# A change to a kernel

A Trainium2 kernel in raw Bass. Each change is traced through the code before it is run; then its result is given, and at the end why.

## The inputs

From the reference program:

~~~python
kernel_name = 'mk_prb_d2_jaxref_r4_0341c4'
~~~

The reference program's inputs, by name, type and shape:

~~~text
L0_attn_hidden_states: float32 [1, 4096, 256]
L0_attn_c_attn_w: float32 [256, 768]
L0_attn_c_attn_b: float32 [768]
L0_attn_c_proj_w: float32 [256, 256]
L0_attn_c_proj_b: float32 [256]
L0_ffn_kernel: bfloat16 [256, 256]
L0_ffn_input_scale: float32 [1]
L0_ffn_kernel_scale: float32 [1]
L0_ffn_bias: bfloat16 [256]
L1_attn_Wqkv: float32 [256, 768]
L1_attn_Wproj: float32 [256, 256]
L1_ffn_n1_w: float32 [256]
L1_ffn_n2_w: float32 [256]
L1_ffn_wq: float32 [256, 256]
L1_ffn_wk: float32 [256, 256]
L1_ffn_wv: float32 [256, 256]
L1_ffn_wo: float32 [256, 256]
L1_ffn_qn_w: float32 [16]
L1_ffn_kn_w: float32 [16]
L1_ffn_gate_w: float32 [4, 256]
L1_ffn_e0_up: float32 [512, 256]
L1_ffn_e0_down: float32 [256, 512]
L1_ffn_e1_w1: float32 [512, 256]
L1_ffn_e1_w2: float32 [512, 256]
L1_ffn_e1_down: float32 [256, 512]
L1_ffn_e2_l1: float32 [512, 256]
L1_ffn_e2_l2: float32 [512, 512]
L1_ffn_e2_l3: float32 [512, 512]
L1_ffn_e2_l4: float32 [256, 512]
L1_ffn_e3_down: float32 [256, 256]
L1_ffn_e3_up: float32 [512, 256]
L1_ffn_e3_out: float32 [256, 512]
~~~

## The kernel

This version passes the check below. Parts that the changes do not touch are left out, as marked.

~~~python
from contextlib import ExitStack
import numpy as np
import concourse.bass as bass
from concourse import mybir
F32 = mybir.dt.float32
BF16 = mybir.dt.bfloat16
F16 = mybir.dt.float16
U32 = mybir.dt.uint32
F32R = mybir.dt.float32r
ALU = mybir.AluOpType
ACT = mybir.ActivationFunctionType
AX = mybir.AxisListType
P = 128
TOKENS, DIM = 4096, 256
HEADS, HEAD_DIM = 16, 16
STRIP = 512
STRIPS = TOKENS // STRIP
BLOCKS = STRIP // P
DC = DIM // P
GROUP = 4
GROUPS = HEADS // GROUP
GCOL = 32
# ... lines 23 to 33 left out
LN_EPS = 1e-5
# ... lines 35 to 37 left out
QK = 2 * DIM
# ... lines 39 to 44 left out
        self.engine, self.sem, self.n = engine, sem, 0
    def then(self, instruction):
        instruction.then_inc(self.sem, 1)
        self.n += 1
    def settle(self):
        self.engine.wait_ge(self.sem, self.n)
def rows_of(dram, strip):
    return dram[strip * STRIP:(strip + 1) * STRIP, :].rearrange("(b p) n -> p b n", p=P)
# ... lines 53 to 55 left out
def products(pe, out_ap, left, right, chunks):
    pairs = [(l, r, c) for c in range(chunks) for l, r in ((0, 0), (0, 1), (1, 0))]
    for n, (l, r, c) in enumerate(pairs):
        m = pe.matmul(out_ap, left(l, c), right(r, c), start=(n == 0), stop=(n == len(pairs) - 1))
    return m
def _build(nc, ctx, d, out):
    pe, dve, act, pool, sp = nc.tensor, nc.vector, nc.scalar, nc.gpsimd, nc.sync
    def sem(name):
        return ctx.enter_context(nc.semaphore(name))
    def sbuf(stack, name, shape, dt=F32):
        return stack.enter_context(nc.sbuf_tensor(name, shape, dt))
    def scratch(name, shape, dt=F32):
        return nc.dram_tensor(name, shape, dt).ap()
    base_d = scratch("base_scratch", (TOKENS, DIM))
    x1_d = scratch("x1_scratch", (TOKENS, DIM))
    xn_d = scratch("xn_scratch", (TOKENS, DIM))
    parts_d = [[scratch(f"parts_scratch{a}_{s}", (QK, TOKENS)) for s in range(2)] for a in range(3)]
# ... lines 73 to 76 left out
    psum = ctx.enter_context(nc.psum_tensor("psum", [P, 8, 512], F32))
    ident = sbuf(ctx, "ident", [P, P])
    tri_query = sbuf(ctx, "tri_query", [P, P], BF16)
    consts_in = sem("consts_in")
    chain, pool_chain = Chain(dve, sem("dve_chain")), Chain(pool, sem("pool_chain"))
    w = {}
    def matrix(stack, name, src, n_in, n_out, first=0):
        shape = [P, n_in // P, n_out - first]
        high, low = sbuf(stack, name + "_high", shape, F32R), sbuf(stack, name + "_low", shape, F32R)
        w[name] = (high, low)
        view = src[:, first:n_out].rearrange("(c p) n -> p c n", p=P)
        return [(view[:, c, :], high[:, c, :], low[:, c, :]) for c in range(n_in // P)]
    def stage_end(finals):
        for engine in (pe, dve, act, pool, sp):
            for last_sem, value in finals:
                engine.wait_ge(last_sem, value)
    def newton(ve, rs, t):
        chain.then(dve.tensor_tensor(t, rs, rs, ALU.mult))
        chain.settle()
        chain.then(dve.tensor_tensor(t, t, ve, ALU.mult))
        chain.settle()
        chain.then(dve.tensor_scalar(t, t, -0.5, 1.5, ALU.mult, ALU.add))
        chain.settle()
        return dve.tensor_tensor(rs, rs, t, ALU.mult)
# ... lines 101 to 103 left out
    mask_k2 = sbuf(sparse_early, "mask_k2", [P, 2, 2 * P * STRIDE - STRIP], F16)
    eye2_h = sbuf(sparse_early, "eye2_h", [P, 2, P], F16)
    tri0_q2 = sbuf(sparse_early, "tri0_q2", [P, 2, P], F16)
    tri0_k2 = sbuf(sparse_early, "tri0_k2", [P, 2, P], F16)
    sparse_halves = ((eye2_h, "c_ident_h"), (mask_k2, "c_mask_k"), (tri0_q2, "c_tri0_q"), (tri0_k2, "c_tri0_k"))
    sparse_masks_in = sem("masks_sparse_in")
    SPARSE_MASKS = 16 * (1 + 2 * len(sparse_halves))
    def load_halves(tile, name, loaded):
        for odd in range(2):
# ... lines 113 to 126 stand in the diff
        qk_done, qk_copied, v_done, v_biased = sem("qk0_done"), sem("qk0_copied"), sem("v0_done"), sem("v0_biased")
        parts_turned, part_high_set, part_low_set = sem("parts0_turned"), sem("part0_high_set"), sem("part0_low_set")
        ones_filled, ones_stored = sem("ones_filled"), sem("ones_stored")
        strided_set, strided_stored = sem("strided_set"), sem("strided_stored")
        gemm8_done, y_copied, summed = sem("gemm8_done"), sem("y_copied"), sem("base_summed")
        stage = [sbuf(st1, f"stage1_{i}", [P, 3 * DIM]) for i in range(DC)]
        bqkv = sbuf(st1, "bqkv0", [P, 3 * DIM])
        bqk_t = sbuf(st1, "bqk_t", [P, QK // P])
        bproj = sbuf(st1, "bproj0", [P, DIM])
# ... lines 136 to 142 stand in the diff
        q8_b = sbuf(st1, "q8_b", [P, DC, STRIP])
        q8_c = sbuf(st1, "q8_c", [P, DC, STRIP])
        q8_x = sbuf(st1, "q8_x", [P, DC, STRIP], BF16)
        xns = [sbuf(st1, f"xn_s{i}", [P, BLOCKS, DIM]) for i in range(2)]
        xt = [(sbuf(st1, f"xt_high{i}", [P, DC, STRIP], F32R), sbuf(st1, f"xt_low{i}", [P, DC, STRIP], F32R)) for i in range(2)]
        xqs = [sbuf(st1, f"xq_s{i}", [P, DC, STRIP], BF16) for i in range(2)]
        qkns = [sbuf(st1, f"qkn_s{i}", [P, BLOCKS, QK]) for i in range(2)]
        ves = [sbuf(st1, f"ve_s{i}", [P, BLOCKS, HEADS * GCOL]) for i in range(2)]
# ... lines 151 to 168 stand in the diff
                              (kraw[:], d["L0_ffn_kernel"].rearrange("(c p) n -> p c n", p=P)),
                              (bias8[:], d["L0_ffn_bias"].partition_broadcast(P)),
                              (scales[:, 0:1], d["L0_ffn_input_scale"].partition_broadcast(P)),
                              (scales[:, 1:2], d["L0_ffn_kernel_scale"].partition_broadcast(P))):
                sp.dma_start(tile, src).then_inc(weights_in, 16)
# ... lines 174 to 213 stand in the diff
            for s in range(STRIPS):
                high_low = xt[s % 2]
                pe.wait_ge(xt_split, s + 1)
                for b in range(BLOCKS):
                    tok = slice(b * P, (b + 1) * P)
                    i = BLOCKS * s + b
                    if i >= 2:
                        pe.wait_ge(qk_copied, i - 1)
                    products(pe, psum[:, 4 + i % 2, :], lambda l, c: high_low[l][:, c, tok],
                             lambda r, c: wqkv[r][:, c, 0:QK], DC).then_inc(qk_done, 1)
                    half = b // 2
                    if b % 2 == 0 and s >= 1:
                        pe.wait_ge(y_copied, 2 * (s - 1) + half + 1)
                    m = products(pe, psum[:, 6 + half, b % 2 * DIM:(b % 2 + 1) * DIM], lambda l, c: high_low[l][:, c, tok],
# ... lines 228 to 247 stand in the diff
                    for b in (2 * half, 2 * half + 1):
                        for c in range(DC):
# ... lines 250 to 255 stand in the diff
                act.activation(small[:, 1, :], small[:, 0, :], ACT.Sqrt).then_inc(rooted, 1)
            def high(s):
                act.wait_ge(turned, s + 1)
# ... lines 259 to 265 stand in the diff
                    act.wait_ge(quantised, n)
                act.activation(q8_c[:, :, 0:width], q8_a[:, :, 0:width], ACT.Square).then_inc(squared, 1)
            def square_nans(n, width):
                act.wait_ge(marked, n + 1)
# ... lines 270 to 320 stand in the diff
                chain.then(newton(ve, rs, t))
                chain.settle()
                if s >= 2:
                    dve.wait_ge(turned, s - 1)
                for b in range(BLOCKS):
                    m = dve.tensor_scalar(xn[:, b, :], x[:, b, :], mv[:, b, 0:1], rs[:, b:b + 1], ALU.subtract, ALU.mult)
                    if b < BLOCKS - 1:
                        chain.then(m)
# ... lines 329 to 339 stand in the diff
                chain.settle()
                chain.then(dve.tensor_tensor(a, a, b, ALU.add))
                chain.settle()
                dve.tensor_tensor(a, a, b, ALU.subtract).then_inc(rounded, 1)
            def find_nans(n, width):
                c = q8_c[:, :, 0:width]
                dve.wait_ge(squared, n + 1)
                dve.tensor_scalar(c, c, FP8_FIRST_NAN ** 2, 3e38, ALU.is_ge, ALU.mult).then_inc(marked, 1)
            def write(n, width, out_tile):
                dve.wait_ge(rounded, n + 1)
# ... lines 350 to 362 stand in the diff
                dve.wait_ge(stage_in[c], 16)
                chain.then(dve.tensor_copy(wqkv[0][:, c, :], stage[c][:]))
                chain.settle()
                dve.tensor_tensor(wqkv[1][:, c, :], stage[c][:], wqkv[0][:, c, :].bitcast(F32), ALU.subtract).then_inc(wqkv_split, 1)
            dve.wait_ge(weights_in, 7 * 16)
# ... lines 368 to 380 stand in the diff
                        dve.wait_ge(v_stored[s % 2], 64 * (s // 2))
                    for i in range(2):
                        b = 2 * half + i
                        dve.tensor_tensor(
# ... lines 385 to 435 stand in the diff
            for s in range(STRIPS):
                if s + 1 < STRIPS:
                    base(s + 1)
                take_strided(s)
        embed_sp()
        embed_pe()
# ... lines 442 to 451 stand in the diff
        sparse = jobs == (0,)
        held = 4 if sparse else 8
        loads = 16 * (13 if sparse else 6)
        per_unit = loads + 32
        earlier = 0 if sparse else 4 * (16 * 13 + 32)
        groups = [(a, g) for a in jobs for g in range(GROUPS)]
        units = [(a, g, j if n % 2 == 0 else STRIPS - 1 - j) for n, (a, g) in enumerate(groups) for j in range(STRIPS)]
        sizes = [NSTR // P + 1 if sparse else BLOCKS * (j + 1) for _, _, j in units]
# ... lines 460 to 475 left out
        at = 0
        def emit_tiles(goal):
            nonlocal at
            while at < min(goal, len(ahead)):
                n, tile = ahead[at]
                first_tile = at == 0 or ahead[at - 1][0] != n
# ... lines 482 to 484 left out
                of_unit = at - 4 * (ends[n] - sizes[n])
                if of_unit == 5 and n >= 1:
                    order.append(("hand", n - 1, None))
                at += 1
                if at == 4 * ends[n]:
# ... lines 490 to 513 left out
        with ExitStack() as st:
# ... lines 515 to 556 left out
            def load_keys(queue, group, tokens, loaded):
                a, g = groups[group]
                for odd in range(2):
                    for i, (_, part) in enumerate(TERMS):
                        src = parts_d[a][part][DIM + g * GROUP * HEAD_DIM:DIM + (g + 1) * GROUP * HEAD_DIM, tokens]
                        first_row = odd * HALF + i * HEAD_DIM
                        queue.dma_start(keys[group % 2][first_row:first_row + HEAD_DIM, :, tokens].bitcast(F32),
                                        src.rearrange("(h o e) t -> o e h t", o=2, e=HEAD_DIM)[odd]).then_inc(loaded, 16)
# ... lines 565 to 567 left out
            def load_strided(g):
                for odd in range(2):
                    for i, (_, part) in enumerate(TERMS):
                        src = str_d[part][g * GROUP * HEAD_DIM:(g + 1) * GROUP * HEAD_DIM, :]
                        first_row = odd * HALF + i * HEAD_DIM
                        sp.dma_start(str_keys[g][first_row:first_row + HEAD_DIM, :, :].bitcast(F32),
                                     src.rearrange("(h o e) t -> o e h t", o=2, e=HEAD_DIM)[odd]).then_inc(str_in[g], 16)
                sp.dma_start(str_values[g][:], v_d[0][g].rearrange("(c p e) n -> p c e n", p=P, e=STRIDE)
                             [:, :, STRIDE - 1, :]).then_inc(str_in[g], 16)
            def attend_sp():
                def load_queries(n):
# ... lines 579 to 581 left out
                    for odd in range(2):
                        for i, (part, _) in enumerate(TERMS):
                            src = parts_d[a][part][g * GROUP * HEAD_DIM:(g + 1) * GROUP * HEAD_DIM, j * STRIP:(j + 1) * STRIP]
                            first_row = odd * HALF + i * HEAD_DIM
                            sp.dma_start(queries[n % held][first_row:first_row + HEAD_DIM, :, :].bitcast(F32),
                                         src.rearrange("(h o e) t -> o e h t", o=2, e=HEAD_DIM)[odd]).then_inc(queries_in[n % 8], 16)
                    if sparse:
                        for odd in range(2):
                            for i, (_, part) in enumerate(TERMS):
                                src = parts_d[a][part][DIM + g * GROUP * HEAD_DIM:DIM + (g + 1) * GROUP * HEAD_DIM, j * STRIP:(j + 1) * STRIP]
                                first_row = odd * HALF + i * HEAD_DIM
                                sp.dma_start(keys[n % held][first_row:first_row + HEAD_DIM, :, :].bitcast(F32),
                                             src.rearrange("(h o e) t -> o e h t", o=2, e=HEAD_DIM)[odd]).then_inc(queries_in[n % 8], 16)
                        sp.dma_start(values[n % held][:], v_d[a][g, j * STRIP:(j + 1) * STRIP, :].rearrange("(b p) n -> p b n", p=P)).then_inc(queries_in[n % 8], 16)
                def load_split(i):
                    tiles, loaded, chunks = splits
                    src, high, _ = chunks[i]
                    if i >= 2:
                        sp.wait_ge(split_done, i - 1)
                    sp.dma_start(tiles[i % 2][:, 0:high.shape[1]], src).then_inc(loaded[i % 2], 16)
# ... lines 602 to 615 left out
                for kind, n, what in order:
# ... lines 617 to 626 left out
                    elif kind == "out":
# ... lines 628 to 630 left out
                        sp.dma_start(rows_of(ao_d[a], j)[:, :, cols], aos[n % 2][:]).then_inc(ao_stored[n % 2], 16)
# ... lines 632 to 639 left out
            def attend_pe():
                def rows(h, n):
                    return slice(h % 2 * HALF, h % 2 * HALF + n)
                def add_masks(banks, mask, start, stop):
                    for part in range(2):
                        for odd, bank in banks:
                            own = slice(odd * HALF, (odd + 1) * HALF)
                            addend = mask[own, part, :]
                            if bank.shape[1] > addend.shape[1]:
                                addend = addend.unsqueeze(1).broadcast_to([HALF, BLOCKS, P])
                            m = pe.matmul(bank, eye2[own, part, :], addend, start=start and part == 0, stop=stop and part == 1)
# ... lines 651 to 655 left out
                for kind, n, what in order:
# ... lines 657 to 661 left out
                    if kind in ("tile", "hand", "out"):
                        e = side_at[kind, n, what]
                        bank = psum[:, 5 + e % 3, :]
                        if e >= 3:
                            pe.wait_ge(side_freed, e - 2)
                    if kind == "tile":
# ... lines 668 to 684 left out
                        else:
                            width = (b + 1) * P if kc == j else STRIP
                            m = pe.matmul(bank[:, 0:width], q[rows(h, TROWS), h // 2, b * P:(b + 1) * P],
                                          k[rows(h, TROWS), h // 2, kc * STRIP:kc * STRIP + width], start=True, stop=True)
                        m.then_inc(side_filled, 1)
                    elif kind == "hand":
                        pe.wait_ge(negated, past + n + 1)
                        pe.transpose(bank[0:MROWS * GROUP * BLOCKS, 0:P], neg_parts[n % 2][:].bitcast(F32).rearrange("p o s h b -> p (o s h b)"),
                                     ident[:]).then_inc(side_filled, 1)
                    elif kind == "out":
                        pe.wait_ge(pv_copied, past + n + 1)
                        for b in range(BLOCKS):
                            m = pe.transpose(bank[:, b * P:(b + 1) * P], outs[n % 2][:, b * P:(b + 1) * P], ident[:])
# ... lines 698 to 702 left out
                    elif kind == "score":
# ... lines 704 to 710 left out
                        pair = [psum[:, at2, :], psum[:, at2 + 1, :]]
                        if not sparse:
                            diagonal = c >= BLOCKS * j
                            first_col = max(0, c - BLOCKS * j) * P
                            for odd in range(2):
                                own, full = rows(odd, SROWS), pair[odd]
# ... lines 717 to 729 left out
                        else:
                            add_masks(list(enumerate(pair)), tri0_k2, True, False)
                            for b in range(BLOCKS):
                                at = b * P
# ... lines 734 to 760 left out
            def attend_act():
                if sparse:
                    act.wait_ge(bias_set, 1)
                for n, (a, g, j) in enumerate(units):
                    for c in range(sizes[n]):
# ... lines 766 to 769 left out
                        for half in range(2):
# ... lines 771 to 775 left out
                            act.activation(probs[i % 6][:, :, first_col:STRIP], psum[:, at2:at2 + 2, first_col:STRIP],
                                           ACT.Exp, scale=SCALE, **extra).then_inc(exp_done, 1)
# ... lines 778 to 780 left out
                    act.activation(outs[n % 2][:], psum[:, 4, :], ACT.Copy).then_inc(pv_copied, 1)
            def attend_dve():
# ... lines 783 to 793 left out
                for kind, n, what in order:
                    if kind == "tile":
# ... lines 796 to 800 left out
                        if kc in ("strided", j):
                            width, mask = STRIP, None
# ... lines 803 to 805 left out
                            else:
                                width = (b + 1) * P
# ... lines 808 to 819 left out
                    elif kind == "negate":
# ... lines 821 to 825 left out
                        high = n3[:, :, 0].rearrange("p o h b -> p h o b")
                        low = n3[:, :, 1].rearrange("p o h b -> p h o b")
# ... lines 828 to 832 left out
                        dve.tensor_tensor(low, negs, high.bitcast(F32), ALU.subtract).then_inc(negated, 1)
                    elif kind == "hand":
# ... lines 835 to 838 left out
                        dve.tensor_copy(neg_rows[n % 2][:], psum[0:MROWS * GROUP * BLOCKS, 5 + e % 3, 0:P]).then_inc(side_freed, 1)
                    elif kind == "out":
# ... lines 841 to 843 left out
                        turned = bank.rearrange("p (b h n) -> p b h n", b=BLOCKS, n=GCOL)
# ... lines 845 to 848 left out
                        dve.tensor_tensor(aos[n % 2][:].rearrange("p b (h n) -> p b h n", h=GROUP), turned[:, :, :, 0:HEAD_DIM],
                                          r[:].unsqueeze(3).broadcast_to([P, BLOCKS, GROUP, HEAD_DIM]), ALU.mult).then_inc(side_freed, 1)
            def attend_pool():
                tiles, loaded, chunks = splits
                def load(group):
                    if group == 1:
                        pool.wait_ge(weighed, ends[0])
                    else:
                        pool.wait_ge(weighed, ends[STRIPS * (group - 1) - 1])
                    load_keys(pool, group, slice(0, TOKENS), keys_in[group % 2])
                    load_values(pool, group)
# ... lines 860 to 863 left out
                for i, (src, high, low) in enumerate(chunks):
                    part = tiles[i % 2][:, 0:high.shape[1]]
# ... lines 866 to 868 left out
                    pool.tensor_tensor(low, part, high.bitcast(F32), ALU.subtract).then_inc(split_done, 1)
# ... lines 870 to 883 left out
        chunk for name, src, n_out in (("wproj0", d["L0_attn_c_proj_w"], DIM), ("w_rotary", d["L1_attn_Wqkv"], 3 * DIM),
                                       ("w_moe_qkv", d["moe_qkv"], 3 * DIM))
        for chunk in matrix(middle_early, name, src, DIM, n_out)]), 0)
    with sparse_early, middle_early, ExitStack() as st3:
        weights_in = sem("middle_weights_in")
        base_in, ao_in = ([sem(f"{k}{i}") for i in range(2)] for k in ("base_in", "ao0_in"))
        x1_stored, xn_stored = ([sem(f"{k}{i}") for i in range(2)] for k in ("x1_stored", "xn1_stored"))
        v_stored = [sem(f"v{i}_stored") for i in (1, 2)]
        parts_stored = [sem(f"parts1_{i}_stored") for i in range(2)]
        ones_set = sem("v1_ones_set")
        ao_turned, ao_high_set, ao_split = sem("ao_turned"), sem("ao_high_set"), sem("ao_split")
        x1_done, x1_summed, var_ready, rooted, normed = (
# ... lines 896 to 898 left out
        head_copied, head_squared, head_summed, scaled, heads_ready = (
            sem("head_copied"), sem("head_squared"), sem("head_summed"), sem("heads_scaled"), sem("heads_ready"))
        v_done, v_copied = sem("v1_done"), sem("v1_copied")
        parts_turned, part_high_set, part_low_set = sem("parts1_turned"), sem("part1_high_set"), sem("part1_low_set")
# ... lines 903 to 906 left out
        xs = [sbuf(st3, f"base_in{i}", [P, BLOCKS, DIM]) for i in range(2)]
        aos = [sbuf(st3, f"ao_in{i}", [P, BLOCKS, DIM]) for i in range(2)]
        aot = (sbuf(st3, "aot_high", [P, DC, STRIP], F32R), sbuf(st3, "aot_low", [P, DC, STRIP], F32R))
        xns = [sbuf(st3, f"xn1_s{i}", [P, BLOCKS, DIM]) for i in range(2)]
        hs = sbuf(st3, "h_s", [P, BLOCKS, DIM])
        xts = [(sbuf(st3, f"xt1_high{i}", [P, DC, STRIP], F32R), sbuf(st3, f"xt1_low{i}", [P, DC, STRIP], F32R)) for i in range(2)]
        qkns = [sbuf(st3, f"qkn1_s{i}", [P, BLOCKS, QK]) for i in range(3)]
        ves = [sbuf(st3, f"ve1_s{i}", [P, BLOCKS, HEADS * GCOL]) for i in range(2)]
        st_, mv = sbuf(st3, "ln1_stats", [P, BLOCKS, 6]), sbuf(st3, "ln1_mv", [P, BLOCKS, 2])
# ... lines 916 to 923 left out
        parts = [tuple(sbuf(st3, f"part1_{i}_{k}", [P, QK // P, STRIP], F32R) for k in ("high", "low")) for i in range(2)]
# ... lines 925 to 939 left out
        def pair(kind, n, half):
            at = 2 * (pair_at[kind, n, half] % 2)
            return psum[:, at:at + 2, :]
# ... lines 943 to 950 left out
        def middle_sp():
            def load(s):
                if s >= 2:
                    sp.wait_ge(x1_stored[s % 2], 16 * (s // 2))
                    sp.wait_ge(normed, s - 1)
                sp.dma_start(xs[s % 2][:], rows_of(base_d, s)).then_inc(base_in[s % 2], 16)
                if s >= 2:
                    sp.wait_ge(ao_turned, s - 1)
                sp.dma_start(aos[s % 2][:], rows_of(ao_d[0], s)).then_inc(ao_in[s % 2], 16)
            def store_x(s):
                sp.wait_ge(x1_summed, 2 * (s + 1))
                sp.dma_start(rows_of(x1_d, s), xs[s % 2][:]).then_inc(x1_stored[s % 2], 16)
                sp.wait_ge(normed, s + 1)
                sp.dma_start(rows_of(xn_d, s), xns[s % 2][:]).then_inc(xn_stored[s % 2], 16)
            def store_v(s, a):
                sp.wait_ge(v_copied, 8 * s + 4 * a)
                for g in range(GROUPS):
                    dst = v_d[a][g, s * STRIP:(s + 1) * STRIP, :].rearrange("(b p) n -> p b n", p=P)
                    sp.dma_start(dst, ves[a - 1][:, :, g * GROUP * GCOL:(g + 1) * GROUP * GCOL]).then_inc(v_stored[a - 1], 16)
            def store_parts(s, a):
                k = parts_at[s, a]
                sp.wait_ge(part_low_set, 2 * (k + 1))
                for i in range(2):
                    dst = parts_d[a][i][:, s * STRIP:(s + 1) * STRIP].rearrange("(m p) t -> p m t", p=P)
                    sp.dma_start(dst, parts[k % 2][i][:].bitcast(F32)).then_inc(parts_stored[k % 2], 16)
            load(0)
            for tile, src in ((n1[:], d["L1_ffn_n1_w"].partition_broadcast(P)),
# ... lines 978 to 980 left out
                sp.dma_start(tile, src).then_inc(weights_in, 16)
# ... lines 982 to 994 left out
        def middle_pe():
            def wait_pair(kind, n, half):
                at = pair_at[kind, n, half]
                if at >= 2:
# ... lines 999 to 1003 left out
                    else:
                        pe.wait_ge(part_low_set, 2 * k + which + 1)
# ... lines 1006 to 1010 left out
            def turn_attention(s):
                wait_pair("ao", s, 0)
                pe.wait_ge(ao_in[s % 2], 16 * (s // 2 + 1))
                turn(aos[s % 2], pair("ao", s, 0)).then_inc(ao_turned, 1)
# ... lines 1015 to 1023 left out
            def turn_x(s):
                wait_pair("x", s, 0)
                pe.wait_ge(normed, s + 1)
                turn(xns[s % 2], pair("x", s, 0)).then_inc(x_turned, 1)
                wait_pair("x", s, 1)
                pe.wait_ge(h_ready, s + 1)
                turn(hs, pair("x", s, 1)).then_inc(x_turned, 1)
            def project(s, a, weight):
                xt = xts[a - 1]
                pe.wait_ge(x_split, 2 * s + a)
                for b in range(BLOCKS):
# ... lines 1035 to 1046 left out
                    products(pe, psum[:, 4 + b % 2, :], lambda l, c: xt[l][:, c, tok],
                             lambda r, c: weight[r][:, c, 0:QK], DC).then_inc(qk_done, 1)
# ... lines 1049 to 1092 left out
            def root(kind, s):
                at = root_at[kind, s]
                act.wait_ge(var_ready, at + 1)
                which = hsmall if kind == "heads" else small
                act.activation(which[:, 1, :], which[:, 0, :], ACT.Sqrt).then_inc(rooted, 1)
# ... lines 1098 to 1245 left out
                    dve.tensor_tensor(low_part[:, fs, :], pair("parts", k, half), high[:, fs, :].bitcast(F32), ALU.subtract).then_inc(part_low_set, 1)
# ... lines 1247 to 1319 left out
    for tile, src in ((wo[:], d["L1_ffn_wo"].rearrange("(c p) n -> p c n", p=P)[:, :, MASKED:DIM]),
                      (wp[:], d["L1_attn_Wproj"].rearrange("(c p) n -> p c n", p=P)),
                      (n2[:], d["L1_ffn_n2_w"].partition_broadcast(P)), (lower[:], d["c_lower"])):
# ... lines 1323 to 1333 left out
        var_ready, rooted, xf_ready, summed = sem("var2_ready"), sem("rooted2"), sem("xf_ready"), sem("end_summed")
# ... lines 1335 to 1352 left out
        turn_bank = psum[:, 0:2, :]
# ... lines 1354 to 1717 left out
    part = np.arange(P)[:, None]
# ... lines 1719 to 1764 left out
~~~

## The check

Each version is built for the chip and then run in the instruction-level simulator with its race detector on. The run must end, and the outputs must be finite and agree with the reference within bounds. A version can fail by a data race, a semaphore race, a deadlock, NaN or inf, wrong values, a read of memory that it has not written, or a refusal by the build. The simulator fills memory that was never written with NaN and refuses most reads of bytes that still belong to an earlier tile.

## Change 1, to the kernel above

~~~diff
--- before.py
+++ after.py
@@ -113,14 +113,15 @@
             sp.dma_start(tile[odd * HALF:(odd + 1) * HALF, :, :],
                          d[name][:, 0:tile.shape[2]].rearrange("(a r) n -> r a n", r=HALF)).then_inc(loaded, 16)
     with ExitStack() as st1:
-        weights_in, base_stored = sem("embed_weights_in"), [sem(f"base_stored{i}") for i in range(3)]
+        weights_in, base_stored = sem("embed_weights_in"), [sem(f"base_stored{i}") for i in range(4)]
         stage_in = [sem(f"wqkv_in{i}") for i in range(DC)]
-        x_in = [sem(f"x_in{i}") for i in range(3)]
+        x_in = [sem(f"x_in{i}") for i in range(4)]
         v_stored = [sem(f"v0_stored{i}") for i in range(2)]
-        parts_stored = sem("parts0_stored")
+        parts_stored = [sem(f"parts0_{i}_stored") for i in range(2)]
         ones_set, based = sem("v0_ones_set"), sem("based")
         var_ready, rooted, normed = sem("var0_ready"), sem("rooted0"), sem("normed0")
         turned, xt_high_set, xt_split = sem("xn_turned"), sem("xt_high_set"), sem("xt_split")
+        xt_rounded, scaled = sem("fp8_xt_rounded"), sem("fp8_scaled")
         wqkv_split = sem("wqkv_split")
         rounded, squared, marked, nan_squared, quantised = (
             sem("fp8_rounded"), sem("fp8_squared"), sem("fp8_marked"), sem("fp8_nan_squared"), sem("fp8_quantised"))
@@ -136,7 +137,7 @@
         kraw = sbuf(st1, "fp8_w_raw", [P, DC, DIM], BF16)
         bias8 = sbuf(st1, "fp8_bias", [P, DIM], BF16)
         scales = sbuf(st1, "fp8_scales", [P, 2])
-        xs = [sbuf(st1, f"x_in{i}", [P, BLOCKS, DIM]) for i in range(3)]
+        xs = [sbuf(st1, f"x_in{i}", [P, BLOCKS, DIM]) for i in range(4)]
         recip = sbuf(st1, "fp8_recip", [P, 2])
         product8 = sbuf(st1, "fp8_product", [P, 1])
         q8_a = sbuf(st1, "q8_a", [P, DC, STRIP])
@@ -151,18 +152,22 @@
         ys = [sbuf(st1, f"y_s{i}", [P, 2, DIM], BF16) for i in range(2)]
         st_, mv = sbuf(st1, "ln_stats", [P, BLOCKS, 6]), sbuf(st1, "ln_mv", [P, BLOCKS, 2])
         small = sbuf(st1, "ln_small", [P, 4, BLOCKS])
-        part_high, part_low = (sbuf(st1, f"part_0_{k}", [P, QK // P, STRIP], F32R) for k in ("high", "low"))
+        parts = [[sbuf(st1, f"part_0_{k}{i}", [P, QK // P, STRIP], F32R) for k in ("high", "low")] for i in range(2)]
         strided = sbuf(st1, "strided_parts", [P, 2, DC, STRIP // STRIDE])
         ones = sbuf(st1, "ones", [P, MROWS * PAIRS * TOKENS // P])
         wqkv = (sbuf(st1, "wqkv0_high", [P, DC, 3 * DIM], F32R), sbuf(st1, "wqkv0_low", [P, DC, 3 * DIM], F32R))
         kq = sbuf(st1, "fp8_w", [P, DC, DIM], BF16)
-        def pair(n):
-            at = 2 * (n % 2)
-            return psum[:, at:at + 2, :]
+        turn_bank = psum[:, 0:2, :]
+        def part_bank(f):
+            return psum[:, 2 + f % 2, :]
         def embed_sp():
+            def load(n):
+                if n >= 4:
+                    sp.wait_ge(base_stored[n % 4], 16 * (n // 4))
+                sp.dma_start(xs[n % 4][:], rows_of(d["L0_attn_hidden_states"], n)).then_inc(x_in[n % 4], 16)
             for tile, name in ((ident, "c_ident"), (tri_query, "c_tri_query")):
                 sp.dma_start(tile[:], d[name]).then_inc(consts_in, 16)
-            sp.dma_start(xs[0][:], rows_of(d["L0_attn_hidden_states"], 0)).then_inc(x_in[0], 16)
+            load(0)
             for tile, src in ((bqkv[:], d["L0_attn_c_attn_b"].partition_broadcast(P)),
                               (bqk_t[:], d["bias_by_feature"]),
                               (bproj[:], d["L0_attn_c_proj_b"].partition_broadcast(P)),
@@ -174,40 +179,48 @@
             w_view = d["L0_attn_c_attn_w"].rearrange("(c p) n -> p c n", p=P)
             for c in range(DC):
                 sp.dma_start(stage[c][:], w_view[:, c, :]).then_inc(stage_in[c], 16)
+            load(1)
             sp.dma_start(mask_q[:], d["c_mask_q"]).then_inc(sparse_masks_in, 16)
             for tile, name in sparse_halves:
                 load_halves(tile, name, sparse_masks_in)
             sp.wait_ge(ones_filled, 1)
             sp.dma_start(ones_d.rearrange("s g t -> (s g t)").rearrange("(p n) -> p n", p=P), ones[:]).then_inc(ones_stored, 16)
             for s in range(STRIPS):
-                if s + 1 < STRIPS:
-                    n = s + 1
-                    if n >= 3:
-                        sp.wait_ge(base_stored[n % 3], 16 * (n // 3))
-                    sp.dma_start(xs[n % 3][:], rows_of(d["L0_attn_hidden_states"], n)).then_inc(x_in[n % 3], 16)
+                if s + 2 < STRIPS:
+                    load(s + 2)
                 sp.wait_ge(v_biased, 4 * (s + 1))
                 for g in range(GROUPS):
                     dst = v_d[0][g, s * STRIP:(s + 1) * STRIP, :].rearrange("(b p) n -> p b n", p=P)
                     sp.dma_start(dst, ves[s % 2][:, :, g * GROUP * GCOL:(g + 1) * GROUP * GCOL]).then_inc(v_stored[s % 2], 16)
-                sp.wait_ge(part_low_set, 2 * (s + 1))
-                for i, part in enumerate((part_high, part_low)):
-                    dst = parts_d[0][i][:, s * STRIP:(s + 1) * STRIP].rearrange("(m p) t -> p m t", p=P)
-                    sp.dma_start(dst, part[:].bitcast(F32)).then_inc(parts_stored, 16)
+                for half in range(2):
+                    sp.wait_ge(part_low_set, 4 * s + 2 * half + 2)
+                    for i, part in enumerate(parts[s % 2]):
+                        dst = parts_d[0][i][half * DIM:(half + 1) * DIM, s * STRIP:(s + 1) * STRIP].rearrange("(m p) t -> p m t", p=P)
+                        sp.dma_start(dst, part[:, 2 * half:2 * half + 2, :].bitcast(F32)).then_inc(parts_stored[s % 2], 16)
                 sp.wait_ge(strided_set, 2 * (s + 1))
                 for i in range(2):
                     dst = str_d[i][:, s * (STRIP // STRIDE):(s + 1) * (STRIP // STRIDE)].rearrange("(m p) t -> p m t", p=P)
                     sp.dma_start(dst, strided[:, i, :, :]).then_inc(strided_stored, 16)
                 sp.wait_ge(summed, 2 * (s + 1))
-                sp.dma_start(rows_of(base_d, s), xs[s % 3][:]).then_inc(base_stored[s % 3], 16)
+                sp.dma_start(rows_of(base_d, s), xs[s % 4][:]).then_inc(base_stored[s % 4], 16)
         def embed_pe():
             def turn(s):
                 if s >= 1:
-                    pe.wait_ge(part_low_set, 2 * (s - 1) + 1)
+                    pe.wait_ge(xt_split, s)
+                    pe.wait_ge(xt_rounded, s)
                 pe.wait_ge(normed, s + 1)
                 for c in range(DC):
                     for b in range(BLOCKS):
-                        m = pe.transpose(pair(3 * s)[:, c, b * P:(b + 1) * P], xns[s % 2][:, b, c * P:(c + 1) * P], ident[:])
+                        m = pe.transpose(turn_bank[:, c, b * P:(b + 1) * P], xns[s % 2][:, b, c * P:(c + 1) * P], ident[:])
                 m.then_inc(turned, 1)
+            def turn_parts(s, half):
+                pe.wait_ge(qk_copied, BLOCKS * (s + 1))
+                for f in (2 * half, 2 * half + 1):
+                    if 4 * s + f >= 2:
+                        pe.wait_ge(part_low_set, 4 * s + f - 1)
+                    for b in range(BLOCKS):
+                        m = pe.transpose(part_bank(f)[:, b * P:(b + 1) * P], qkns[s % 2][:, b, f * P:(f + 1) * P], ident[:])
+                    m.then_inc(parts_turned, 1)
             pe.wait_ge(consts_in, 2 * 16)
             turn(0)
             pe.wait_ge(wqkv_split, DC)
@@ -228,20 +241,9 @@
                                  lambda r, c: wqkv[r][:, c, QK:QK + DIM], DC)
                     if b % 2 == 1:
                         m.then_inc(v_done, 1)
-                for half in range(2):
-                    n = 3 * s + 1 + half
-                    if half == 0 and s >= 1:
-                        pe.wait_ge(part_low_set, 2 * s)
-                    if half == 1:
-                        pe.wait_ge(xt_split, s + 1)
-                    pe.wait_ge(qk_copied, BLOCKS * (s + 1))
-                    for i in range(2):
-                        f = 2 * half + i
-                        for b in range(BLOCKS):
-                            m = pe.transpose(pair(n)[:, i, b * P:(b + 1) * P], qkns[s % 2][:, b, f * P:(f + 1) * P], ident[:])
-                    m.then_inc(parts_turned, 1)
                 if s + 1 < STRIPS:
                     turn(s + 1)
+                turn_parts(s, 0)
                 pe.wait_ge(quantised, s + 2)
                 for half in range(2):
                     pe.wait_ge(v_biased, 4 * s + 2 * half + 2)
@@ -250,6 +252,7 @@
                             m = pe.matmul(psum[:, 6 + half, b % 2 * DIM:(b % 2 + 1) * DIM], xqs[s % 2][:, c, b * P:(b + 1) * P],
                                           kq[:, c, :], start=(c == 0), stop=(c == DC - 1))
                     m.then_inc(gemm8_done, 1)
+                turn_parts(s, 1)
         def embed_act():
             def root(s):
                 act.wait_ge(var_ready, s + 1)
@@ -259,7 +262,23 @@
                 if s >= 2:
                     act.wait_ge(v_done, 2 * (s - 1))
                     act.wait_ge(rounded, s)
-                act.activation(xt[s % 2][0][:], pair(3 * s), ACT.Copy).then_inc(xt_high_set, 1)
+                act.activation(xt[s % 2][0][:], turn_bank, ACT.Copy).then_inc(xt_high_set, 1)
+            def round_xt(s):
+                act.wait_ge(turned, s + 1)
+                if s >= 1:
+                    act.wait_ge(scaled, s)
+                act.activation(q8_x[:], turn_bank, ACT.Copy).then_inc(xt_rounded, 1)
+            def scale_xt(s):
+                act.wait_ge(xt_rounded, s + 1)
+                act.wait_ge(quantised, s + 1)
+                act.activation(q8_a[:], q8_x[:], ACT.Copy, scale=recip[:, 0:1]).then_inc(scaled, 1)
+            def high_parts(s, half):
+                for f in (2 * half, 2 * half + 1):
+                    act.wait_ge(parts_turned, 4 * s + f + 1)
+                    if f == 0 and s >= 2:
+                        act.wait_ge(parts_stored[s % 2], 64 * (s // 2))
+                        act.wait_ge(strided_set, 2 * (s - 1))
+                    act.activation(parts[s % 2][0][:, f, :], part_bank(f), ACT.Identity, bias=bqk_t[:, f:f + 1]).then_inc(part_high_set, 1)
             def square(n, width):
                 act.wait_ge(rounded, n + 1)
                 if n >= 1:
@@ -270,51 +289,50 @@
                 act.activation(q8_c[:, :, 0:width], q8_c[:, :, 0:width], ACT.Square).then_inc(nan_squared, 1)
             root(0)
             high(0)
+            round_xt(0)
             square(0, DIM)
             square_nans(0, DIM)
             act.wait_ge(weights_in, 7 * 16)
+            scale_xt(0)
             for s in range(STRIPS):
                 for b in range(BLOCKS):
                     i = BLOCKS * s + b
                     act.wait_ge(qk_done, i + 1)
                     if b == 0 and s >= 2:
-                        act.wait_ge(parts_turned, 2 * (s - 1))
+                        act.wait_ge(parts_turned, 4 * (s - 1))
                     act.activation(qkns[s % 2][:, b, :], psum[:, 4 + i % 2, :], ACT.Copy).then_inc(qk_copied, 1)
                     if b == 1:
                         square(s + 1, STRIP)
-                        if s + 1 < STRIPS:
-                            root(s + 1)
-                    if b == 2:
-                        square_nans(s + 1, STRIP)
-                if s >= 1:
-                    act.wait_ge(parts_stored, 32 * s)
-                    act.wait_ge(strided_set, 2 * s)
-                for half in range(2):
-                    act.wait_ge(parts_turned, 2 * s + half + 1)
-                    for i in range(2):
-                        f = 2 * half + i
-                        act.activation(part_high[:, f, :], pair(3 * s + 1 + half)[:, i, :], ACT.Identity,
-                                       bias=bqk_t[:, f:f + 1]).then_inc(part_high_set, 1)
+                    if b == 2 and s + 1 < STRIPS:
+                        root(s + 1)
+                square_nans(s + 1, STRIP)
                 if s + 1 < STRIPS:
                     high(s + 1)
+                high_parts(s, 0)
+                if s + 1 < STRIPS:
+                    round_xt(s + 1)
+                    scale_xt(s + 1)
                 for half in range(2):
                     act.wait_ge(gemm8_done, 2 * s + half + 1)
                     if s >= 1:
                         act.wait_ge(summed, 2 * (s - 1) + half + 1)
                     act.activation(ys[half][:].rearrange("p b n -> p (b n)"), psum[:, 6 + half, :], ACT.Copy,
                                    scale=product8[:, 0:1]).then_inc(y_copied, 1)
+                high_parts(s, 1)
         def embed_dve():
             ve, sd, rs, t = (small[:, i, :] for i in range(4))
+            def moments(s):
+                x = xs[s % 4]
+                dve.wait_ge(x_in[s % 4], 16 * (s // 4 + 1))
+                for b in range(BLOCKS):
+                    chain.then(dve.bn_stats(st_[:, b, :], x[:, b, :]))
+                chain.settle()
+                for b in range(BLOCKS):
+                    chain.then(dve.bn_aggr(mv[:, b, :], st_[:, b, :]))
+                chain.settle()
+                dve.tensor_scalar(ve, mv[:, :, 1], LN_EPS, None, ALU.add).then_inc(var_ready, 1)
             def norm(s):
-                x, xn = xs[s % 3], xns[s % 2]
-                dve.wait_ge(x_in[s % 3], 16 * (s // 3 + 1))
-                for b in range(BLOCKS):
-                    chain.then(dve.bn_stats(st_[:, b, :], x[:, b, :]))
-                chain.settle()
-                for b in range(BLOCKS):
-                    chain.then(dve.bn_aggr(mv[:, b, :], st_[:, b, :]))
-                chain.settle()
-                dve.tensor_scalar(ve, mv[:, :, 1], LN_EPS, None, ALU.add).then_inc(var_ready, 1)
+                x, xn = xs[s % 4], xns[s % 2]
                 dve.wait_ge(rooted, s + 1)
                 chain.then(dve.reciprocal(rs, sd))
                 chain.settle()
@@ -329,11 +347,9 @@
                 m.then_inc(normed, 1)
             def low(s):
                 dve.wait_ge(xt_high_set, s + 1)
-                dve.tensor_tensor(xt[s % 2][1][:], pair(3 * s), xt[s % 2][0][:].bitcast(F32), ALU.subtract).then_inc(xt_split, 1)
-            def round_fp8(n, src, scale_column, width):
+                dve.tensor_tensor(xt[s % 2][1][:], turn_bank, xt[s % 2][0][:].bitcast(F32), ALU.subtract).then_inc(xt_split, 1)
+            def round_fp8(width):
                 a, b = q8_a[:, :, 0:width], q8_b[:, :, 0:width]
-                chain.then(dve.tensor_scalar(a, src, recip[:, scale_column:scale_column + 1], None, ALU.mult))
-                chain.settle()
                 chain.then(dve.tensor_scalar(b.bitcast(U32), a.bitcast(U32), 0x7F800000, None, ALU.bitwise_and))
                 chain.settle()
                 chain.then(dve.tensor_scalar(b, b, 2.0 ** -6, 1.5 * 2.0 ** 20, ALU.max, ALU.mult))
@@ -350,13 +366,16 @@
                 dve.wait_ge(nan_squared, n + 1)
                 dve.scalar_tensor_tensor(out=out_tile, in0=q8_c[:, :, 0:width], scalar=0.0, in1=q8_a[:, :, 0:width],
                                          op0=ALU.mult, op1=ALU.add).then_inc(quantised, 1)
-            def quantise(s):
-                high, lo = xt[s % 2]
-                dve.wait_ge(xt_split, s + 1)
-                chain.then(dve.tensor_tensor(q8_x[:], high[:].bitcast(F32), lo[:].bitcast(F32), ALU.add))
-                chain.settle()
-                dve.wait_ge(quantised, s + 1)
-                round_fp8(s + 1, q8_x[:], 0, STRIP)
+            def low_parts(s, half):
+                for f in (2 * half, 2 * half + 1):
+                    dve.wait_ge(part_high_set, 4 * s + f + 1)
+                    if f == 0 and s >= 2:
+                        dve.wait_ge(parts_stored[s % 2], 64 * (s // 2))
+                        dve.wait_ge(strided_set, 2 * (s - 1))
+                    high, low_part = parts[s % 2]
+                    dve.scalar_tensor_tensor(out=low_part[:, f, :], in0=part_bank(f), scalar=bqk_t[:, f:f + 1],
+                                             in1=high[:, f, :].bitcast(F32), op0=ALU.add, op1=ALU.subtract).then_inc(part_low_set, 1)
+            moments(0)
             norm(0)
             low(0)
             for c in range(DC):
@@ -368,13 +387,23 @@
             chain.then(dve.tensor_tensor(product8[:], scales[:, 0:1], scales[:, 1:2], ALU.mult))
             chain.then(dve.reciprocal(recip[:], scales[:]))
             chain.settle()
-            round_fp8(0, kraw[:], 1, DIM)
+            chain.then(dve.tensor_scalar(q8_a[:, :, 0:DIM], kraw[:], recip[:, 1:2], None, ALU.mult))
+            chain.settle()
+            round_fp8(DIM)
             find_nans(0, DIM)
             write(0, DIM, kq[:])
-            quantise(0)
             dve.wait_ge(ones_set, 2)
             for s in range(STRIPS):
                 vt = ves[s % 2]
+                dve.wait_ge(scaled, s + 1)
+                round_fp8(STRIP)
+                if s >= 1:
+                    low_parts(s - 1, 1)
+                if s + 1 < STRIPS:
+                    moments(s + 1)
+                find_nans(s + 1, STRIP)
+                if s + 1 < STRIPS:
+                    norm(s + 1)
                 for half in range(2):
                     dve.wait_ge(v_done, 2 * s + half + 1)
                     if half == 0 and s >= 2:
@@ -385,51 +414,37 @@
                             vt[:, b, :].rearrange("p (h n) -> p h n", n=GCOL)[:, :, 0:HEAD_DIM],
                             psum[:, 6 + half, i * DIM:(i + 1) * DIM].rearrange("p (h n) -> p h n", n=HEAD_DIM),
                             bqkv[:, QK:QK + DIM].rearrange("p (h n) -> p h n", n=HEAD_DIM), ALU.add).then_inc(v_biased, 1)
-                    if half == 0:
-                        if s + 1 < STRIPS:
-                            norm(s + 1)
-                        find_nans(s + 1, STRIP)
                 if s >= 2:
                     dve.wait_ge(gemm8_done, 2 * (s - 1))
                 write(s + 1, STRIP, xqs[s % 2][:])
-                for half in range(2):
-                    for i in range(2):
-                        f = 2 * half + i
-                        dve.wait_ge(part_high_set, 4 * s + f + 1)
-                        if half == 0 and i == 0 and s >= 1:
-                            dve.wait_ge(parts_stored, 32 * s)
-                            dve.wait_ge(strided_set, 2 * s)
-                        m = dve.scalar_tensor_tensor(out=part_low[:, f, :], in0=pair(3 * s + 1 + half)[:, i, :], scalar=bqk_t[:, f:f + 1],
-                                                     in1=part_high[:, f, :].bitcast(F32), op0=ALU.add, op1=ALU.subtract)
-                    m.then_inc(part_low_set, 1)
                 if s + 1 < STRIPS:
                     low(s + 1)
+                low_parts(s, 0)
                 for half in range(2):
                     y = ys[half]
                     dve.wait_ge(y_copied, 2 * s + half + 1)
                     chain.then(dve.tensor_tensor(y[:], y[:], bias8[:].unsqueeze(1).broadcast_to([P, 2, DIM]), ALU.add))
                     chain.settle()
                     dve.wait_ge(based, s + 1)
-                    x_half = xs[s % 3][:, 2 * half:2 * half + 2, :]
+                    x_half = xs[s % 4][:, 2 * half:2 * half + 2, :]
                     dve.tensor_tensor(x_half, x_half, y[:], ALU.add).then_inc(summed, 1)
-                if s + 1 < STRIPS:
-                    quantise(s + 1)
+            low_parts(STRIPS - 1, 1)
         def embed_pool():
             pool.memset(ones[:], 1.0).then_inc(ones_filled, 1)
             for tile in ves:
                 pool.memset(tile[:], 1.0).then_inc(ones_set, 1)
             def base(s):
                 pool.wait_ge(normed, s + 1)
-                x = xs[s % 3]
+                x = xs[s % 4]
                 for b in range(BLOCKS):
                     m = pool.tensor_tensor(x[:, b, :], x[:, b, :], bproj[:], ALU.add)
                 m.then_inc(based, 1)
             def take_strided(s):
-                pool.wait_ge(part_low_set, 2 * (s + 1))
+                pool.wait_ge(part_low_set, 4 * (s + 1))
                 pool.wait_ge(part_high_set, 4 * (s + 1))
                 if s >= 1:
                     pool.wait_ge(strided_stored, 32 * s)
-                for i, part in enumerate((part_high, part_low)):
+                for i, part in enumerate(parts[s % 2]):
                     pool.tensor_copy(strided[:, i, :, :], part[:, DC:2 * DC, STRIDE - 1::STRIDE].bitcast(F32)).then_inc(strided_set, 1)
             pool.wait_ge(weights_in, 7 * 16)
             base(0)
@@ -442,10 +457,10 @@
         embed_act()
         embed_dve()
         embed_pool()
-        stage_end([(gemm8_done, 2 * STRIPS), (y_copied, 2 * STRIPS), (summed, 2 * STRIPS), (part_low_set, 2 * STRIPS), (ones_stored, 16),
+        stage_end([(gemm8_done, 2 * STRIPS), (y_copied, 2 * STRIPS), (summed, 2 * STRIPS), (part_low_set, 4 * STRIPS), (ones_stored, 16),
                    (strided_set, 2 * STRIPS), (strided_stored, 32 * STRIPS), (sparse_masks_in, SPARSE_MASKS),
-                   (v_stored[0], 64 * 4), (v_stored[1], 64 * 4), (parts_stored, 32 * STRIPS),
-                   (base_stored[0], 16 * 3), (base_stored[1], 16 * 3), (base_stored[2], 16 * 2)])
+                   (v_stored[0], 64 * 4), (v_stored[1], 64 * 4), (parts_stored[0], 64 * 4), (parts_stored[1], 64 * 4)]
+                  + [(base_stored[i], 16 * 2) for i in range(4)])
     queries_in, ao_stored = [sem(f"queries_in{i}") for i in range(8)], [sem(f"aos_stored{i}") for i in range(2)]
     pv_copied, negated = sem("pv_copied"), sem("negated")
     def attend(jobs, stage, splits, past):
~~~

### Trace

1. Hunks, in order.
- Semaphores: `base_stored` and `x_in` go from 3 to 4; `parts_stored` becomes a pair; `xt_rounded` and `scaled` are new.
- `xs` goes to 4 buffers, and `part_high/part_low` become `parts[2][2]`. `pair(n)` (banks 0-3) becomes `turn_bank` (banks 0-1) and `part_bank(f)` (bank 2 or 3).
- SP: `load(n)` runs two strips ahead, and parts are stored in halves.
- PE: `turn` waits on `xt_split` and `xt_rounded`; `turn_parts(s, half)` signals per f, with half 0 before gemm8 and half 1 after it.
- ACT: `round_xt`, `scale_xt` and `high_parts` are new, and the order changes.
- DVE: `moments` is split from `norm`; `round_fp8(width)` loses its scaling; `low_parts` is new; `quantise` is removed.
- Pool: indices and counts. `stage_end`: counts.

2. Space. Added per partition: one `xs` of 4·256·4 = 4096 bytes, and two parts tiles of 4·512·4 = 8192 bytes each, 20480 in all. Many allocations are left out, so the total cannot be formed.

3. PSUM banks. QK products use 4 and 5, V and gemm8 use 6 and 7, turns use 0 and 1, parts use 2 and 3. `turn(s)` rewrites 0-1 after `xt_split >= s` and `xt_rounded >= s`, so after DVE `low(s-1)` and ACT `round_xt(s-1)`. `high(s-1)` precedes `low(s-1)` through `xt_high_set`.
   Can `low(s)` on DVE and `round_xt(s)` on ACT read `turn_bank` at once? `low(s)` waits `xt_high_set >= s+1`. `round_xt(s)` waits `turned >= s+1` and `scaled >= s`, with no wait on `xt_split`. For s = 0: ACT runs `high(0)`, then `round_xt(0)` immediately; DVE runs `low(0)` as soon as `high(0)` signals. Both read banks 0 and 1 on all four quadrants, and nothing orders the two reads.

4. Does anything else order that pair? For s = 0, `scaled` is not waited on, and `turned >= 1` is already met by `high(0)`. DVE's `low(0)` has only `xt_high_set >= 1`. They start together. For s+1 in the loop, ACT runs `high(s+1)`, then `high_parts(s, 0)`, which needs only `parts_turned` and the parts buffers, then `round_xt(s+1)`. DVE runs `low(s+1)` after `high(s+1)`, then `low_parts(s, 0)`. There too nothing makes `round_xt` wait for `low`.
   The Trainium skill's PSUM page states that ScalarE-read with VectorE-read on one bank and quadrant raises `PSUM_COLLISION`, reads included. The check counts a PSUM bank conflict among data races. The strip 0 case is unordered on every schedule.

5. Is the same shape present in the passing code? There `high` alone on ACT read `pair(3*s)`, and `low` read it after `xt_high_set`; `quantise` read SBUF copies instead of PSUM. Parts: `high_parts` f=0 reads bank 2, signals, and `low_parts` f=0 then reads bank 2 while ACT moves to f=1 in bank 3. In the old code the two f of a half were likewise in separate banks `[:, i, :]`. So a concurrent ACT and DVE read of one bank is new with `round_xt`.

6. Parts banks further. `turn_parts` f waits `part_low_set >= 4s+f-1`: for s=0 f=2 that is 1, so f=0 has been read by DVE, and by ACT before it. For s=1 f=0: 3, so f=2 of strip 0 is done. ACT's `high_parts` f=2 waits `parts_turned >= 4s+3`, after that write. Ordered.

7. Parts buffers. `high_parts(2, 0)` f=0 waits `parts_stored[0] >= 64`, which is 4 stores of 16 for strip 0, and `strided_set >= 2`, Pool's two copies of strip 0. SP issues 2 halves × 2 tiles = 4 DMAs per strip, so the count of 64 is full. DVE waits likewise. End: `parts_stored[i]` = 64·4, four strips each. Closed.
   SP waits `part_low_set >= 4s+2` before half 0, and that DVE step follows ACT's high for the same f.

8. `xs`. `load(4)` waits `base_stored[0] >= 16`; SP issues it at s=2, after the store of strip 0, which has only been issued. `sp.wait_ge` blocks until landed. `load(2)` and `load(3)` take fresh buffers. `moments(s)` waits `x_in[s%4] >= 16*(s//4+1)`. Each `base_stored[i]` ends at 32. Closed.

9. q8 buffers. `scale_xt(n)` writes `q8_a` after `quantised >= n+1`, when `write(n)` has read it. `scale_xt(0)` reads `recip`, written by DVE before `round_fp8(DIM)`; `quantised >= 1` follows `write(0)`, which follows that `chain.settle()`. `round_xt(s)` rewrites `q8_x` after `scaled >= s`. `q8_x` is BF16, and ACT Copy from PSUM to SBUF bf16 is legal. `round_fp8` on DVE waits `scaled >= s+1`.

10. `small` across the split. `moments(s+1)` writes `ve`, which is also an operand of `newton` in `norm(s)`; `norm(s)` settles its chain before its last operations. `mv` is rewritten by the next `bn_aggr` after `norm(s)` has read it; the final `tensor_scalar` of `norm(s)` signals `normed`, not the chain, but many waited steps of DVE come between, among them `low(s)` behind `xt_high_set`, which depends on `normed` through PE. Closed.

11. Deadlock, first strip. ACT at s=0: b=1 `square(1)` needs `rounded` 2 from `round_fp8(STRIP)`, fed by `scaled` 1. b=2 `root(1)` needs `moments(1)`, which has no ACT dependency beyond that. `square_nans(1)` needs `marked` from `find_nans(1)`, before `norm(1)`. `high(1)` needs `turn(1)`, needing `normed` 2, `xt_split` 1 and `xt_rounded` 1. `v_done` for DVE comes from the PE loop, which needs `qk_copied`, given by ACT. `write(1)` gives `quantised` 2, which `scale_xt(1)` and PE gemm8 need. `high_parts(0,0)` needs `turn_parts(0,0)`, after `turn(1)`. No cycle here. In strip 1, DVE's `low_parts(0,1)` comes after `round_fp8(STRIP)`; ACT's `high_parts(0,1)` precedes the strip 1 `qk_copied`, and `turn_parts(0,1)` follows gemm8(0). It closes.

12. Weighing. Waits, counts and buffers agree, and the values would be right if the reads were harmless. The one fault is the unordered pair in step 4: `round_xt` on ACT against `low` on DVE, both reading banks 0-1 with no wait between, met already at strip 0. The uncertainty is whether the detector treats two reads as a conflict; the skill's rule for the chip includes them. The forecast is a data race by PSUM bank conflict.

Verdict before the run: it fails with a data race (chance of passing: 35 in 100).

### Result

The version failed with a data race.

~~~text
PsumBankConflict: PSUM bank conflict (core 0): DVE READ(psum) and the earlier Activation READ(psum) both use PSUM bank 0, partitions 0-31, and nothing orders them: the earlier instruction is Activation instruction #3 and engine DVE is only synchronized with Activation instructions through #2.
Prior Instruction I-1002 : ACT Activation wait:S[xn_turned]>=1 out=[dt.bfloat16@q8_x_set:[[1024, 128], [1, 1024]]] in=[dt.float32@psum_set:[[4096, 128], [1, 1024]], 0, 1, 0] func=ActivationFunctionType.Copy  update:S[fp8_xt_rounded]++1
Current Instruction I-1353 : DVE TensorTensor wait:S[xt_high_set]>=1 out=[dt.float32r@xt_low0_set:[[1024, 128], [1, 1024]]] in=[dt.float32@psum_set:[[4096, 128], [1, 1024]], dt.float32@xt_high0_set:[[1024, 128], [1, 1024]]] op=AluOpType.subtract  update:S[xt_split]++1
~~~

## Trying a fix

Steps 3 and 4 found this: I-1002 is `round_xt(0)`, Activation instruction #3, and I-1353 is `low(0)`, synchronized only through #2, `high(0)`. They meet in bank 0, partitions 0-31. `round_xt(s)` must wait for `xt_split`, leaving DVE's order alone.

~~~diff
--- before.py
+++ after.py
@@ -265,5 +265,5 @@
                 act.activation(xt[s % 2][0][:], turn_bank, ACT.Copy).then_inc(xt_high_set, 1)
             def round_xt(s):
-                act.wait_ge(turned, s + 1)
+                act.wait_ge(xt_split, s + 1)
                 if s >= 1:
                     act.wait_ge(scaled, s)
~~~

`xt_split >= s + 1` puts `round_xt(s)` after `low(s)`, which follows `high(s)` and so `turned`. No cycle arises: `low(s + 1)` needs only `xt_high_set` and earlier DVE work, and `write(s + 1)` needs `nan_squared`, which ACT gives before `high(s + 1)`. The parts banks already alternate under waits. No space or count changes. The remaining risk is a second fault that this early stop hid, in left-out lines or in the values, so a pass is likely. Chance of passing: 87 in 100.

The patched version passed the check.

The pass confirms that `round_xt` against `low` on `turn_bank` was the fault and that no second one lay behind it in the simulator; the patched version was not run on a chip. The patch cures it: `xt_split` is raised when `low` completes. It gives up only the freedom of those two reads to overlap, which was the fault itself, or to run with `round_xt` first, and loses no order by dropping `turned`, since `low` follows it through `xt_high_set`.

## Why change 1 failed

The deciding rule is that ACT and DVE may not touch one PSUM bank and quadrant unordered, reads included. The Trainium skill's PSUM page gives it for the chip, where it measured this pairing: `PSUM_COLLISION`, status 1004 and mostly wrong data when the reads overlap. This kernel was not run on a chip. Before the change, `quantise` summed the SBUF copies `high` and `lo`, so ACT read the turned strip once, ahead of `low`.

The trace in hindsight. The forecast was right, and steps 3 and 4 decided it: the pair they name is the reported one. The recount agrees with the trace: 20480 added bytes, 64 per strip on `parts_stored`, 32 at the end on each `base_stored`, and `part_low_set` targets of 1 and 3 in step 6. The result settles step 12's doubt whether two reads count as a conflict: they do. The patched version's pass supports the closures of steps 6 to 11, under the simulator only, and shows that step 2's growth fits. Step 2 alone stopped at left-out allocations, and said so. No second fault was named, and none showed.

To carry over. When a change adds a second engine's read of a PSUM bank and quadrant, check that waits, direct or through other engines, put one of the two reads after the other; a shared wait on the producer orders neither, and ACT and DVE reads of one bank and quadrant conflict when nothing orders them.
